# A change to a kernel

A Trainium2 kernel in raw Bass. Each change is traced through the code before it is run; then its result is given, and at the end why.

## The inputs

From the reference program:

~~~python
kernel_name = 'mk_xattn_ffn_d1_seqx_r2_5c1a54'
~~~

The reference program's inputs, by name, type and shape:

~~~text
x: float32 [2, 1024, 2048]
ctx_4096: float32 [2, 2048, 2048]
L0_xattn_x1_scale: float32 [1]
L0_xattn_x1_zp: float32 [1]
L0_xattn_x2_scale: float32 [1]
L0_xattn_x2_zp: float32 [1]
L0_ffn_w_gate: float32 [1024, 2048]
L0_ffn_s_wgate: float32 [1024]
L0_ffn_w_up: float32 [1024, 2048]
L0_ffn_s_wup: float32 [1024]
L0_ffn_w_down: float32 [2048, 1024]
L0_ffn_s_wdown: float32 [2048]
L0_ffn_inv_gate: float32 [2048]
L0_ffn_inv_up: float32 [2048]
L0_ffn_inv_inter: float32 [1024]
~~~

## The kernel

This version passes the check below. Parts that the changes do not touch are left out, as marked.

~~~python
import concourse.bass as bass
from concourse import mybir
from contextlib import ExitStack
EPS = 1e-5
QUANT_FLOOR = 1e-8
INV_QMAX = 1.0 / 127.0
LIMIT = 10.0
CENTRE = 128.0
EXPONENT = 0x7F800000
def build(nc, x, ctx_in, s1_in, z1_in, s2_in, z2_in, w_gate, sw_gate, w_up, sw_up, w_down, sw_down,
          inv_gate, inv_up, inv_inter, out):
    fp32, fp16, bf16 = mybir.dt.float32, mybir.dt.float16, mybir.dt.bfloat16
    u8, i8, u32 = mybir.dt.uint8, mybir.dt.int8, mybir.dt.uint32
    ALU, ACT, AX = mybir.AluOpType, mybir.ActivationFunctionType, mybir.AxisListType
    ds = bass.ds
    B, M, D = x.shape
    I = w_gate.shape[0]
    P = 128
    NT = B * M // P
    TB = NT // B
    KT = D // P
    KI = I // P
    CW = 512
    NCH = D // CW
    BLK = 4
    G1 = NT * NCH
    XR = 6
    CS = 5
    QUADS = B * NCH * 4
    LASTROW = NT // BLK * NCH - 1
# ... lines 31 to 33 left out
    x2_d = nc.dram_tensor("x2_scratch", (NT * P, D), fp32).ap()
    qi_d = nc.dram_tensor("qi_scratch", (NT * P, I), fp16).ap()
    whi_d = nc.dram_tensor("w_hi_scratch", (I, D), fp16).ap()
    wlo_d = nc.dram_tensor("w_lo_scratch", (I, D), fp16).ap()
    rs_d = nc.dram_tensor("row_scales", (2 * I + D,), fp32).ap()
    with ExitStack() as stack:
        base = (nc.sbuf_base + 63) // 64 * 64
        KB = 1024
        def at(name, kb, shape, dt):
            return nc.alloc_sbuf_tensor_at(name, shape, dt, offset=base + int(kb * KB))
        def sem(name):
            return stack.enter_context(nc.semaphore(name))
        slots_c = at("ctx_slots", 0, [P, 8, KT, CW], fp16)
        slots_w = at("gate_up_slots", 0, [P, 8, KT, 2, CW // 2], fp16)
        slots_d = at("down_slots", 0, [P, 8, KI, 2, CW], fp16)
        X = at("x_tiles", 80, [P, XR, D], fp32)
        Z = 128
        cst = at("ctx_stage", Z, [P, 2, 4, CW], fp32)
        cst_more = [at("ctx_stage2", 64, [P, 4, CW], fp32), at("ctx_stage3", 72, [P, 4, CW], fp32)]
        wst = [at("w_stage0", Z + 16, [P, D], fp32), at("w_stage1", Z, [P, D], fp32)]
        whi = [at("w_hi0", Z + 24, [P, D], fp16), at("w_hi1", Z + 8, [P, D], fp16)]
        wlo = [at("w_lo0", Z + 12, [P, D], fp16), at("w_lo1", Z + 74, [P, D], fp16)]
        wjunk = [at("w_abs_junk0", Z + 24, [P, D], bf16), at("w_abs_junk1", Z + 8, [P, D], bf16)]
        q1T = at("q1T", Z + 28, [P, XR, KT, P], fp16)
        colb = at("col_bias", Z + 52, [P, CS, CW], fp32)
        xq = [at("x_q16_even", Z + 62, [P, D], fp16), at("x_q16_odd", Z + 74, [P, D], fp16)]
        xi8 = at("x_i8", Z + 66, [P, D], i8)
        acc = at("ctx_colacc", Z + 68, [P, 4, CW], fp16)
        cu8 = at("ctx_u8", Z + 72, [P, 4, CW], u8)
        swgu_b = at("gate_up_scales_b", Z, [P, 4, CW], fp32)
        gu = at("gate_and_up", Z + 8, [P, 2, CW], fp32)
        invi_b = at("inv_inter_b", Z + 12, [P, I], fp32)
        inter = at("inter_bf16", Z + 24, [P, I], bf16)
        qi8 = at("qi_i8", Z + 24, [P, I], i8)
        qi16 = at("qi_f16", Z + 26, [P, I], fp16)
        QT = [at("qT_even", Z + 28, [P, 2, KT, P], fp16), at("qT_odd", Z + 16, [P, 2, KT, P], fp16)]
# ... lines 70 to 75 left out
        q16 = at("q_f16", Z + 74, [P, D], fp16)
        tmp = at("down_tmp", Z, [P, 4, CW], fp32)
        qiT = at("qiT", Z + 36, [P, XR, KI, P], fp16)
        swd_b = at("down_scale_b", Z + 52, [P, NCH, CW], fp32)
        dst = [at("d_stage0", Z + 62, [P, I], fp32), at("d_stage1", Z + 70, [P, I], fp32)]
        dhi = [at("d_hi0", Z + 66, [P, I], fp16), at("d_hi1", Z + 74, [P, I], fp16)]
# ... lines 82 to 87 left out
        def small(n):
            used[0] += n
            assert used[0] <= 384
            return smalls[:, used[0] - n:used[0]]
# ... lines 92 to 101 left out
        z1c = small(1)
        cbs, rta, rtb = small(1), small(1), small(1)
        sw = small(2 * KI + KT)
        swa = small(2 * KI + KT)
        wsum, wsc, wisc = small(2), small(2), small(1)
        amax, rq = small(1), small(1)
        sgu = small(4)
        si, si_now = small(NT), small(1)
        ps = stack.enter_context(nc.psum_tensor("ps", [P, 8, CW], fp32))
        params_in, sw_in, setup = sem("params_in"), sem("sw_in"), sem("setup")
        scalars_ready, const_ready = sem("scalars_ready"), sem("const_ready")
        x_loaded = [sem(f"x_loaded{i}") for i in range(XR)]
        mv_ready, ln_ready, x_quantised, xq_ready = sem("mv_ready"), sem("ln_ready"), sem("x_quantised"), sem("xq_ready")
        q1t_ready = [sem(f"q1t_ready{i}") for i in range(BLK)]
        x2_stored = [sem(f"x2_stored{i}") for i in range(BLK)]
        c_loaded = [sem(f"c_loaded{i}") for i in range(4)]
        c_quant, c_cast = sem("c_quant"), sem("c_cast")
        acc_step, acc_ready, colsum_done, colbias_ready = sem("acc_step"), sem("acc_ready"), sem("colsum_done"), sem("colbias_ready")
        pe_done, evac_done, xadj_done = sem("pe_done"), sem("evac_done"), sem("xadj_done")
        pool_chain, stats_ready = sem("pool_chain"), sem("stats_ready")
        w_loaded = [sem("w_loaded0"), sem("w_loaded1")]
        hi_moved = [sem("hi_moved0"), sem("hi_moved1")]
        lo_moved = [sem("lo_moved0"), sem("lo_moved1")]
        hi_kept, lo_kept = sem("hi_kept"), sem("lo_kept")
        kept_hi_moved = [sem("kept_hi_moved0"), sem("kept_hi_moved1")]
        kept_lo_moved = [sem("kept_lo_moved0"), sem("kept_lo_moved1")]
        swa_ready = sem("swa_ready")
        wsum_ready, wsc_step, wsc_ready = sem("wsum_ready"), sem("wsc_step"), sem("wsc_ready")
        hi_ready, lo_ready = sem("hi_ready"), sem("lo_ready")
        rs_stored = sem("rs_stored")
        invg_in, invu_in, invi_in = sem("invg_in"), sem("invu_in"), sem("invi_in")
# ... lines 133 to 144 left out
        out_stored = [sem(f"out_stored{s}") for s in range(XR)]
        groups = [(g % BLK, g // BLK) for g in range(16)]
        groups += [(BLK + g // 8 * 2 + g % 2, g % 8 // 2) for g in range(16)]
        groups += [(2 * BLK + g % BLK, g // BLK) for g in range(16)]
        groups += [(3 * BLK + g // 4 * 2 + g % 2, g % 4 // 2) for g in range(8)]
        groups += [(3 * BLK + g % BLK, 2 + g // BLK) for g in range(8)]
        chunk_of = [c + NCH * (m // TB) for m, c in groups]
        last_group = {m: max(g for g in range(G1) if groups[g][0] == m) for m in range(NT)}
        chunk_end = [max(g for g in range(G1) if chunk_of[g] == j) + 1 for j in range(B * NCH)]
        quad_at = {}
        for j, at_groups in ((1, (0, 1, 2, 3)), (2, (4, 5, 6, 7)), (3, (8, 9, 10, 11)), (4, (14, 15, 16, 17)),
                             (5, (26, 28, 29, 30)), (6, (31, 32, 33, 34)), (7, (35, 36, 37, 38))):
            for i, g in enumerate(at_groups):
                quad_at[g] = 4 * j + i
        last_add_at = {0: 0, 4: 1, 8: 2, 12: 3, 18: 4, 31: 5, 35: 6, 39: 7}
        stage_of = [q % 4 if q < 16 else q % 2 for q in range(QUADS)]
        before = [max([p for p in range(q) if stage_of[p] == stage_of[q]], default=None) for q in range(QUADS)]
        stages = [cst[:, 0, :, :], cst[:, 1, :, :]] + [stage[:, :, :] for stage in cst_more]
        def quad_in(q):
            return 16 * sum(stage_of[p] == stage_of[q] for p in range(q + 1))
        colsum_at = {0: 0, 4: 1, 8: 2, 12: 3, 21: 4, 32: 5, 36: 6, 40: 7}
        ln_at = {12: 4, 13: 5, 18: 6, 19: 7, 21: 8, 22: 9, 25: 10, 27: 11, 39: 12, 40: 13, 48: 14, 49: 15}
        PAIR = [(4, 7), (0, 3), (1, 2), (5, 6)]
        jobs = [(k, t) for k in (2, 3) for t in range(4)]
        KEPT = len(jobs)
        jobs += [(1, 2), (1, 3), (0, 2), (0, 3), (0, 0), (0, 1), (1, 0), (1, 1)]
        jobs += [(k, t) for k in range(4, 8) for t in range(4)]
        jobs_until = [max(n for n, job in enumerate(jobs) if job[0] == k) + 1 for k in range(8)]
        NJ = 2 * KI
        def w_rows(n):
            part, t = jobs[n]
            if part >= 4:
                return w_down[((part - 4) * 4 + t) * P:((part - 4) * 4 + t + 1) * P, :]
            return (w_gate, w_up)[part % 2][(part // 2 * 4 + t) * P:(part // 2 * 4 + t + 1) * P, :]
        free_at = {3: chunk_end[3], 7: last_group[11] + 1, 4: chunk_end[4], 0: chunk_end[5], 1: chunk_end[6],
                   2: chunk_end[7], 5: G1, 6: G1}
        kept_at = {4 + 4 * n: n for n in range(KEPT)}
        job_at = {41: 8, 42: 9, 50: 10, 51: 11, 53: 12, 55: 13, 57: 14, 59: 15}
        LO_OF = [1] * KEPT + [n % 2 for n in range(KEPT, NJ - 1)] + [0]
        def moves(n):
            return 16 * ((n - KEPT) // 2 + 1)
        D_SLOT, D_FREE = [4, 0, 3, 1], [1, 2, 2, 3]
        FIRST = XR * NCH
        groups3 = [(g % XR, g // XR) for g in range(FIRST)]
        def halves(ap):
            return ap.rearrange("p (a b) -> p a b", a=2)
        def pair(k):
            a, b = PAIR[k]
            return slots_w[:, a:b + 1:b - a, :, :, :]
        def wait_apart(eng, semaphore, value):
            if not isinstance(value, int):
                value = eng.snap(eng.to_reg(value))
                eng.wait_ge(const_ready, 1)
            eng.wait_ge(semaphore, value)
        block = stack.enter_context(nc.Block())
        @block.sync
        def _(sp):
            def load_x(m):
                if m >= XR:
                    sp.wait_ge(x2_stored[(m - XR) % BLK], 16 * ((m - XR) // BLK + 1))
                sp.dma_start(X[:, m % XR, :], x_f[m * P:(m + 1) * P, :]).then_inc(x_loaded[m % XR], 16)
            def transpose_x(m):
                sp.wait_ge(xq_ready, m + 1)
                if m >= XR:
                    sp.wait_ge(pe_done, last_group[m - XR] + 1)
                sp.dma_start_transpose(q1T[:, m % XR, :, :], xq[m % 2 if m < BLK else 0][:, :]).then_inc(q1t_ready[m % BLK], 16)
            def store_x2(m):
                sp.wait_ge(evac_done, last_group[m] + 1)
                sp.dma_start(x2_d[m * P:(m + 1) * P, :], X[:, m % XR, :]).then_inc(x2_stored[m % BLK], 16)
# ... lines 214 to 222 left out
            def move_w(n, parts=(0, 1)):
                k, t = jobs[n]
                if n < NJ:
                    slot = PAIR[k][t // 2]
                    sp.wait_ge(pe_done, free_at[slot])
                    if slot >= 5:
                        for m in ((10, 11) if slot == 7 else range(NT - BLK, NT)):
                            sp.wait_ge(x2_stored[m % BLK], 16 * (m // BLK + 1))
                    cols = slice(t % 2 * P, (t % 2 + 1) * P)
                    to = [slots_w[:, slot, :, hl, cols] for hl in range(2)]
                    hi, lo = whi[n % 2], wlo[LO_OF[n]]
                else:
                    slot = D_SLOT[k - 4]
                    sp.wait_ge(pe_done, 2 * G1 - 4 + D_FREE[k - 4])
                    to = [slots_d[:, slot, :, hl, t * P:(t + 1) * P] for hl in range(2)]
                    hi, lo = dhi[n % 2], dlo[n % 2]
                if 0 in parts:
                    sp.wait_ge(hi_ready, n + 1)
                    sp.dma_start_transpose(to[0], hi[:, :]).then_inc(hi_moved[n % 2], 16)
                if 1 in parts:
                    sp.wait_ge(lo_ready, n + 1)
                    sp.dma_start_transpose(to[1], lo[:, :]).then_inc(lo_moved[n % 2], 16)
            def keep_w(n, part):
                ready, kept, buf, to = ((hi_ready, hi_kept, whi[0], whi_d), (lo_ready, lo_kept, wlo[1], wlo_d))[part]
                sp.wait_ge(ready, n + 1)
                sp.dma_start(to[n * P:(n + 1) * P, :], buf[:, :]).then_inc(kept, 16)
            def move_kept(n):
                k, t = jobs[n]
                slot = PAIR[k][t // 2]
                sp.wait_ge(pe_done, free_at[slot])
                if slot >= 5:
                    for m in range(NT - BLK, NT):
                        sp.wait_ge(x2_stored[m % BLK], 16 * (m // BLK + 1))
                sp.wait_ge(hi_kept, 16 * KEPT)
                sp.wait_ge(lo_kept, 16 * KEPT)
                cols = slice(t % 2 * P, (t % 2 + 1) * P)
                for hl, (moved, src) in enumerate(((kept_hi_moved, whi_d), (kept_lo_moved, wlo_d))):
                    if n >= 2:
                        sp.wait_ge(moved[n % 2], 16 * (n // 2))
                    sp.dma_start_transpose(slots_w[:, slot, :, hl, cols], src[n * P:(n + 1) * P, :])\
                      .then_inc(moved[n % 2], 16)
            def load_x2_first():
                sp.wait_ge(q1t_ready[(NT - 1) % BLK], 16 * (NT // BLK))
                sp.wait_ge(colsum_done, B * NCH)
                sp.wait_ge(c_cast, QUADS)
                sp.wait_ge(x2_stored[0], 16)
                sp.dma_start(bufA[:, :], x2_d[0:P, :]).then_inc(x2_loaded, 16)
                sp.wait_ge(pe_done, last_group[11] + 1)
                sp.dma_start(invg_b[:, :], inv_gate.partition_broadcast(P)).then_inc(invg_in, 16)
            def load_invu_first():
                sp.wait_ge(xadj_done, G1)
                sp.dma_start(bufB[:, :], inv_up.partition_broadcast(P)).then_inc(invu_first, 16)
            def transpose_q(which, t, s):
                wait_apart(sp, q16_ready[which], t + 1)
                if isinstance(t, int) and t == 0:
                    sp.wait_ge(pe_done, G1 - 3 + which)
                else:
                    wait_apart(sp, pe_done, t * 4 + (G1 - 8 + 3 + which))
                sp.dma_start_transpose(QT[s][:, which, :, :], q16[:, :]).then_inc(qT_ready[which][s], 16)
            def load_x2(t):
                wait_apart(sp, q8_ready[0], t)
                sp.dma_start(bufA[:, :], x2_d[ds(t * P, P), :]).then_inc(x2_loaded, 16)
            def store_qi(t):
                wait_apart(sp, qi16_ready, t + 1)
                sp.dma_start(qi_d[ds(t * P, P), :], qi16[:, :]).then_inc(qi_stored, 16)
            events = []
            for m in range(NT):
                events.append((last_group[m] + 1.3, store_x2, (m,)))
                if m + XR < NT:
                    events.append((last_group[m] + 2.8, load_x, (m + XR,)))
            for g, m in ln_at.items():
                events.append((g + 2.3, transpose_x, (m,)))
            for g, n in job_at.items():
                slot = PAIR[jobs[n][0]][jobs[n][1] // 2]
                events.append((max(g + 1.7, free_at[slot] + (1.5 if slot == 7 else 0) + n * 0.01), move_w, (n, (0,))))
                events.append((max(g + 2.5, free_at[slot] + (1.5 if slot == 7 else 0) + n * 0.01), move_w, (n, (1,))))
            for g, n in kept_at.items():
                events.append((g + 5.35, keep_w, (n, 0)))
                events.append((g + 5.4, keep_w, (n, 1)))
            for n in range(2):
                events.append((62.5 + 0.1 * n, move_kept, (n,)))
            events.append((51.8, load_x2_first, ()))
            events.append((52.4, load_invu_first, ()))
            events.append((60.2, load_x2, (1,)))
            events.append((61.1, transpose_q, (0, 0, 0)))
            events.append((63.0, transpose_q, (1, 0, 0)))
            for _, what, which in sorted(events, key=lambda e: e[0]):
                what(*which)
            sp.wait_ge(pe_done, G1)
            sp.dma_start(invu_b[:, :], inv_up.partition_broadcast(P)).then_inc(invu_in, 16)
            for b in range(2):
                sp.wait_ge(lo_moved[b], moves(NJ - 2 + b))
            sp.dma_start(invi_b[:, :], inv_inter.partition_broadcast(P)).then_inc(invi_in, 16)
            for n in range(2, 4):
                move_kept(n)
            transpose_q(0, 1, 1)
            load_x2(2)
            for n in range(4, KEPT):
                move_kept(n)
            transpose_q(1, 1, 1)
            def position2(t, s):
                store_qi(t - 1)
                transpose_q(0, t + 1, 1 - s)
                if not isinstance(t, int) or t + 2 < NT:
                    load_x2(t + 2)
                transpose_q(1, t + 1, 1 - s)
# ... lines 329 to 336 left out
            def slot3(t):
                return t if t < XR else (t - XR) % 5
            def fetch_qi(t):
                q = slot3(t)
                sp.dma_start_transpose(qiT[:, q, :, :], qi_d[t * P:(t + 1) * P, :]).then_inc(qiT_ready[q], 16)
            def fetch_x2(t):
                q = slot3(t)
                sp.dma_start(X[:, q, :], x2_d[t * P:(t + 1) * P, :]).then_inc(x2r_loaded[q], 16)
            def store_out(t):
                q = slot3(t)
                sp.wait_ge(res_ready, FIRST - XR + t + 1 if t < XR else t * NCH + NCH)
                sp.dma_start(out_f[t * P:(t + 1) * P, :], X[:, q, :]).then_inc(out_stored[q], 16)
            sp.wait_ge(xs_ready[1], NT)
# ... lines 350 to 352 left out
            for n in range(NJ + 4, NJ + 7):
                move_w(n)
            sp.wait_ge(pe_done, 2 * G1)
            for t in range(3):
                fetch_x2(t)
# ... lines 358 to 366 left out
            for t in range(NT):
                store_out(t)
                new = t + XR if t < 5 else t + 5
                if t != 5 and new < NT:
                    sp.wait_ge(out_stored[slot3(t)], 16 * (1 if t < XR else 2))
                    fetch_qi(new)
                    fetch_x2(new)
            for q in range(XR):
                sp.wait_ge(out_stored[q], 16 * sum(slot3(t) == q for t in range(NT)))
        @block.scalar
        def _(act):
            act.preload_act_table(ACT.Silu)
            def load_quad(q):
                j, kq = q // 4, q % 4
                if before[q] is not None:
                    act.wait_ge(c_quant, before[q] + 1)
                act.dma_start(stages[stage_of[q]],
                              ctx_f[j // NCH, :, 4 * kq:4 * kq + 4, (j % NCH) * CW:(j % NCH + 1) * CW])\
                   .then_inc(c_loaded[stage_of[q]], 16)
            def cast_quad(q):
                j, kq = q // 4, q % 4
                act.wait_ge(c_quant, q + 1)
                for new in range(QUADS):
                    if before[new] == q:
                        load_quad(new)
                if j >= CS:
                    act.wait_ge(pe_done, chunk_end[j - CS])
                nc.scalar.activation(slots_c[:, j % CS, 4 * kq:4 * kq + 4, :], cu8[:, :, :], ACT.Copy,
                                     bias=-CENTRE).then_inc(c_cast, 1)
            act.dma_start(qp[:, 2:3], s2_in.partition_broadcast(P)).then_inc(params_in, 16)
            act.dma_start(qp[:, 3:4], z2_in.partition_broadcast(P)).then_inc(params_in, 16)
            for q in range(4):
                load_quad(q)
            def quantise_x(m):
                act.wait_ge(ln_ready, m + 1)
                act.wait_ge(x_loaded[m % XR], 16 * (m // XR + 1))
                if m >= 1:
                    act.wait_ge(xq_ready, m)
                nc.scalar.activation(xi8[:, :], X[:, m % XR, :], ACT.Identity, bias=b1[:, m:m + 1],
                                     scale=a1[:, m:m + 1]).then_inc(x_quantised, 1)
                act.wait_ge(x_quantised, m + 1)
                if m >= 2:
                    old = m - 2 if m <= BLK else m - 1
                    act.wait_ge(q1t_ready[old % BLK], 16 * (old // BLK + 1))
                nc.scalar.activation(xq[m % 2 if m < BLK else 0][:, :], xi8[:, :], ACT.Copy,
                                     accum_out=rowsum[:, m:m + 1]).then_inc(xq_ready, 1)
            def col_bias(j, g):
                act.wait_ge(colsum_done, j + 1)
                if j >= CS:
                    act.wait_ge(xadj_done, chunk_end[j - CS])
                nc.scalar.activation(colb[:, j % CS, :], ps[:, (g + 3) % 8, :], ACT.Identity, bias=0.0,
                                     scale=cbs[:, 0:1]).then_inc(colbias_ready, 1)
            def load_w(n):
                if n == NJ or n == NJ + 1:
                    act.wait_ge(xs_ready[1], NT)
                    act.wait_ge(q8_ready[0], NT)
                    act.wait_ge(qT_ready[1][1], 16 * (NT // 2))
                elif n <= KEPT:
                    if n:
                        act.wait_ge(lo_ready, n)
                elif n == KEPT + 1:
                    act.wait_ge(c_quant, QUADS)
                else:
                    act.wait_ge(lo_ready, n - 1)
                stage = wst[0] if n < KEPT else (wst if n < NJ else dst)[n % 2]
                act.dma_start(stage[:, :], w_rows(n)).then_inc(w_loaded[n % 2], 16)
            def split_abs(n):
                b = n % 2
                s = 0 if n < KEPT else b
                stage, junk = (wst[s], wjunk[s]) if n < NJ else (dst[b], djunk[b])
                act.wait_ge(w_loaded[b], 16 * (n // 2 + 1))
                if 1 <= n <= KEPT:
                    act.wait_ge(hi_kept, 16 * n)
                elif n >= KEPT + 2 and n not in (NJ, NJ + 1):
                    act.wait_ge(hi_moved[b], moves(n - 2))
                nc.scalar.activation(junk[:, :], stage[:, :], ACT.Abs, accum_out=wsum[:, b:b + 1]).then_inc(wsum_ready, 1)
            def split_hi(n):
                b = n % 2
                s = 0 if n < KEPT else b
                stage, hi = (wst[s], whi[s]) if n < NJ else (dst[b], dhi[b])
                act.wait_ge(wsc_ready, n + 1)
                nc.scalar.activation(hi[:, :], stage[:, :], ACT.Identity, bias=0.0,
                                     scale=wsc[:, b:b + 1]).then_inc(hi_ready, 1)
            def split_next(n):
                split_hi(n)
                if n + 1 < len(jobs) and n + 1 != NJ:
                    split_abs(n + 1)
                if n + 2 < len(jobs) and n + 2 not in (NJ, NJ + 1):
                    load_w(n + 2)
            def h_bf16(t, s):
                act.wait_ge(ln_ready, t + (NT + 1))
                if not isinstance(t, int) or t >= 1:
                    act.wait_ge(xs_ready[1], t)
                act.wait_ge(x2_loaded, t * 16 + 16)
                nc.scalar.activation(hb[:, :], bufA[:, :], ACT.Identity, bias=b2[:, s:s + 1],
                                     scale=a2[:, s:s + 1]).then_inc(hb_ready, 1)
            def cast_q(which, t, count, s):
                act.wait_ge(q8_ready[which], t + 1)
                if which == 1:
                    act.wait_ge(qT_ready[0][s], count)
                elif not isinstance(t, int) or t >= 1:
                    act.wait_ge(qT_ready[1][1 - s], count)
                nc.scalar.activation(q16[:, :], q8[:, :], ACT.Copy).then_inc(q16_ready[which], 1)
            act.wait_ge(scalars_ready, 1)
            quantise_x(0)
            cast_quad(0)
            cast_quad(1)
            quantise_x(1)
            cast_quad(2)
            cast_quad(3)
            quantise_x(2)
            quantise_x(3)
            for g in range(G1):
                if g in quad_at:
                    cast_quad(quad_at[g])
                if g in colsum_at:
                    col_bias(colsum_at[g], g)
                if g in ln_at:
                    quantise_x(ln_at[g])
                if g - 3 in kept_at:
                    split_hi(kept_at[g - 3])
                if g - 2 in kept_at:
                    split_abs(kept_at[g - 2])
                if g in kept_at:
                    load_w(kept_at[g])
                if g == 39:
                    load_w(KEPT)
                    load_w(KEPT + 1)
                if g == 40:
                    split_abs(KEPT)
                if g in job_at:
                    split_next(job_at[g])
                if g == 54:
                    h_bf16(0, 0)
                if g == 58:
                    act.wait_ge(lo_moved[1], moves(NJ - 3))
                    cast_q(0, 0, 16, 0)
                if g == 61:
                    cast_q(1, 0, 16, 0)
            h_bf16(1, 1)
            cast_q(0, 1, 16, 1)
            def silu(t, half):
                act.wait_ge(evac_done, t * 4 + (G1 + 2 * half + 1))
                nc.scalar.activation(gu[:, 0, :], gu[:, 0, :], ACT.Silu).then_inc(silu_ready, 1)
            def cast_qi(t):
                act.wait_ge(qi8_ready, t + 1)
                if not isinstance(t, int) or t >= 1:
                    act.wait_ge(qi_stored, t * 16)
                nc.scalar.activation(qi16[:, :], qi8[:, :], ACT.Copy).then_inc(qi16_ready, 1)
            def position(t, s, ahead, count):
                silu(t, 0)
                if ahead:
                    h_bf16(t + 1, 1 - s)
                    cast_q(0, t + 1, count, 1 - s)
                silu(t, 1)
                if ahead:
                    cast_q(1, t + 1, count + (16 if s == 1 else 0), 1 - s)
                cast_qi(t)
            silu(0, 0)
# ... lines 526 to 546 left out
        def _(pool):
            steps = [0]
            def link(ins):
                steps[0] += 1
                ins.then_inc(pool_chain, 1)
                pool.wait_ge(pool_chain, steps[0])
            nc.gpsimd.memset(ones[:, :], 1.0).then_inc(const_ready, 1)
            link(nc.gpsimd.memset(nhalf[:, :], -0.5))
            def load_scales():
                for k in range(4):
                    part = (sw_gate, sw_up)[k % 2][k // 2 * CW:(k // 2 + 1) * CW]
                    pool.dma_start(sw[:, 4 * k:4 * k + 4], part.rearrange("(t p) -> p t", p=P),
                                   allow_slow_non_contiguous=True).then_inc(sw_in, 16)
                pool.dma_start(sw[:, 2 * KI:], sw_down.rearrange("(t p) -> p t", p=P),
                               allow_slow_non_contiguous=True).then_inc(sw_in, 16)
            STORED = [2, 3, 0, 1, 4, 5, 6, 7]
            def store_scales(k):
                pool.wait_ge(swa_ready, jobs_until[k])
                if STORED.index(k):
                    pool.wait_ge(rs_stored, 16 * STORED.index(k))
                pool.dma_start(rs_d[k * CW:(k + 1) * CW].rearrange("(t p) -> p t", p=P), swa[:, 4 * k:4 * k + 4],
                               allow_slow_non_contiguous=True).then_inc(rs_stored, 16)
            def spread_scales(k):
                pool.wait_ge(rs_stored, 16 * (STORED.index(k) + 1))
                if k < 4:
                    pool.wait_ge(lo_ready, NJ)
                    to = swgu_b[:, k, :]
                else:
                    pool.wait_ge(q8_ready[1], NT)
                    to = swd_b[:, k - 4, :]
                pool.dma_start(to, rs_d[k * CW:(k + 1) * CW].partition_broadcast(P)).then_inc(sw_b_in[k], 16)
            def ln1_scalars(m):
                pool.wait_ge(mv_ready, m + 1)
                link(nc.gpsimd.tensor_scalar(ptmp[:, :], mv1[:, 2 * m + 1:2 * m + 2], EPS, None, ALU.add))
                link(nc.gpsimd.tensor_tensor(ptmp[:, :], ptmp[:, :], nhalf[:, :], ALU.pow))
                if m >= 1:
                    pool.wait_ge(ln_ready, m)
                link(nc.gpsimd.tensor_scalar(a1[:, m:m + 1], ptmp[:, :], is1[:, 0:1], None, ALU.mult))
                link(nc.gpsimd.tensor_scalar(pneg[:, :], a1[:, m:m + 1], -1.0, None, ALU.mult))
                nc.gpsimd.tensor_scalar(b1[:, m:m + 1], mv1[:, 2 * m:2 * m + 1], pneg[:, 0:1], z1c[:, 0:1],
                                        ALU.mult, ALU.add).then_inc(ln_ready, 1)
            def adjust(g):
                (m, c), j = groups[g], chunk_of[g]
                if c == 0:
                    pool.wait_ge(xq_ready, m + 1)
                    link(nc.gpsimd.tensor_scalar(rterm[:, m:m + 1], rowsum[:, m:m + 1], rta[:, 0:1], rtb[:, 0:1],
                                                 ALU.mult, ALU.add))
                    link(nc.gpsimd.tensor_scalar(X[:, m % XR, :], X[:, m % XR, :], 1.0, rterm[:, m:m + 1],
                                                 ALU.mult, ALU.add))
                pool.wait_ge(colbias_ready, j + 1)
                part = X[:, m % XR, c * CW:(c + 1) * CW]
                nc.gpsimd.tensor_tensor(part, part, colb[:, j % CS, :], ALU.add).then_inc(xadj_done, 1)
            pool.wait_ge(scalars_ready, 1)
            for m in range(BLK):
# ... lines 601 to 638 left out
            def gate_up_scales():
                for k in STORED[:4]:
                    store_scales(k)
                for k in range(4):
                    spread_scales(k)
                pool.wait_ge(invu_in, 16)
            smooth(1, 1, gate_up_scales)
            with pool.Fori(1, NT // 2) as p:
                for s in range(2):
                    smooth(p * 2 + s, s)
            def residual(g, q, c, buf, count):
                pool.wait_ge(evac_done, g + (2 * G1 + 1))
                pool.wait_ge(x2r_loaded[q], count)
                part = X[:, q, c * CW:(c + 1) * CW]
                nc.gpsimd.tensor_tensor(part, part, tmp[:, buf, :], ALU.add).then_inc(res_ready, 1)
            for k in (4, 5):
                store_scales(k)
# ... lines 656 to 667 left out
        def _(dve):
            n_setup = [0]
            def link(ins):
                n_setup[0] += 1
                ins.then_inc(setup, 1)
                dve.wait_ge(setup, n_setup[0])
# ... lines 674 to 684 left out
            def quant_quad(q):
                dve.wait_ge(c_loaded[stage_of[q]], quad_in(q))
                if q >= 1:
                    dve.wait_ge(c_cast, q)
                nc.vector.tensor_scalar(cu8[:, :, :], stages[stage_of[q]], is2[:, 0:1], qp[:, 3:4],
                                        ALU.mult, ALU.add).then_inc(c_quant, 1)
            def col_add(q):
# ... lines 692 to 700 left out
                else:
                    dve.wait_ge(acc_step, 2 * j + kq - 1)
                    ins = nc.vector.tensor_tensor(acc[:, :, :], acc[:, :, :], part, ALU.add)
                ins.then_inc(acc_ready if kq == 3 else acc_step, 1)
            def row_stats(src, mv, n):
                if not isinstance(n, int) or n >= 1:
                    dve.wait_ge(mv_ready, n)
                for c in range(NCH):
                    ins = nc.vector.bn_stats(stats[:, 6 * c:6 * c + 6], src[:, c * CW:(c + 1) * CW])
                ins.then_inc(stats_ready, 1)
                wait_apart(dve, stats_ready, n + 1)
                nc.vector.bn_aggr(mv, stats[:, :]).then_inc(mv_ready, 1)
            def ln1_stats(m):
                dve.wait_ge(x_loaded[m % XR], 16 * (m // XR + 1))
                row_stats(X[:, m % XR, :], mv1[:, 2 * m:2 * m + 2], m)
            def evacuate(g):
                m, c = groups[g]
                dve.wait_ge(pe_done, g + 1)
                dve.wait_ge(xadj_done, g + 1)
                part = X[:, m % XR, c * CW:(c + 1) * CW]
                nc.vector.scalar_tensor_tensor(part, ps[:, g % 8, :], s12[:, 0:1], part,
                                               ALU.mult, ALU.add).then_inc(evac_done, 1)
            def split_scale(n):
                b, col = n % 2, 4 * jobs[n][0] + jobs[n][1]
                power = wsc[:, b:b + 1]
                dve.wait_ge(wsum_ready, n + 1)
                if n >= 2:
                    dve.wait_ge(lo_ready, n - 1)
                nc.vector.tensor_scalar(power, wsum[:, b:b + 1], 1e-30, None, ALU.max).then_inc(wsc_step, 1)
                dve.wait_ge(wsc_step, 3 * n + 1)
                nc.vector.tensor_scalar(power.bitcast(u32), power.bitcast(u32), EXPONENT, EXPONENT,
                                        ALU.bitwise_and, ALU.bitwise_xor).then_inc(wsc_step, 1)
                dve.wait_ge(wsc_step, 3 * n + 2)
                nc.vector.tensor_scalar(power, power, 8192.0, None, ALU.mult).then_inc(wsc_ready, 1)
                dve.wait_ge(wsc_ready, n + 1)
                if n >= 1:
                    dve.wait_ge(swa_ready, n)
                nc.vector.reciprocal(wisc[:, :], power).then_inc(wsc_step, 1)
                dve.wait_ge(wsc_step, 3 * n + 3)
                nc.vector.tensor_tensor(swa[:, col:col + 1], sw[:, col:col + 1], wisc[:, :], ALU.mult)\
                  .then_inc(swa_ready, 1)
            def split_lo(n):
                b = n % 2
                s = 0 if n < KEPT else b
                stage, hi, lo = (wst[s], whi[s], wlo[LO_OF[n]]) if n < NJ else (dst[b], dhi[b], dlo[b])
                dve.wait_ge(hi_ready, n + 1)
                if n == 0:
                    dve.wait_ge(q1t_ready[BLK - 1], 16)
                elif n < NJ:
                    for m in [m for m in range(n) if LO_OF[m] == LO_OF[n]][-1:]:
                        if m < KEPT:
                            dve.wait_ge(lo_kept, 16 * KEPT if n >= KEPT else 16 * n)
                        else:
                            dve.wait_ge(lo_moved[m % 2], moves(m))
                elif n >= NJ + 2:
                    dve.wait_ge(lo_moved[b], moves(n - 2))
                nc.vector.scalar_tensor_tensor(lo[:, :], stage[:, :], wsc[:, b:b + 1], hi[:, :],
                                               ALU.mult, ALU.subtract).then_inc(lo_ready, 1)
            def split_next(n):
                split_lo(n)
                if n + 1 < len(jobs) and n + 1 != NJ:
                    split_scale(n + 1)
            def quantise(which, t, s, first):
                buf = (bufA, bufB)[which]
                scale = sgu[:, 2 * s + which:2 * s + which + 1]
                dve.wait_ge(xs_ready[which], t + 1)
                nc.vector.tensor_reduce(amax[:, :], buf[:, :], AX.X, ALU.max, apply_absolute_value=True)\
                  .then_inc(q_step, 1)
                dve.wait_ge(q_step, first + 1)
                if not isinstance(t, int) or t >= 2:
                    dve.wait_ge(evac_done, t * 4 + (G1 - 4))
                nc.vector.tensor_scalar(scale, amax[:, :], INV_QMAX, QUANT_FLOOR, ALU.mult, ALU.max).then_inc(q_step, 1)
                dve.wait_ge(q_step, first + 2)
                if which == 1:
                    dve.wait_ge(q8_ready[0], t + 1)
                elif isinstance(t, int) and t == 1:
                    dve.wait_ge(q8_ready[1], 1)
                elif not isinstance(t, int) or t >= 2:
                    dve.wait_ge(qi8_ready, t - 1)
                nc.vector.reciprocal(rq[:, :], scale).then_inc(q_step, 1)
                dve.wait_ge(q_step, first + 3)
                if which == 1:
                    dve.wait_ge(q16_ready[0], t + 1)
                elif not isinstance(t, int) or t >= 1:
                    dve.wait_ge(q16_ready[1], t)
                nc.vector.tensor_scalar(q8[:, :], buf[:, :], rq[:, 0:1], None, ALU.mult).then_inc(q8_ready[which], 1)
            ln1_stats(0)
            quant_quad(0)
# ... lines 789 to 791 left out
            col_add(1)
            quant_quad(3)
            col_add(2)
            ln1_stats(2)
            ln1_stats(3)
            for g in range(G1):
                if g in quad_at:
                    quant_quad(quad_at[g])
                    if quad_at[g] % 4:
                        col_add(quad_at[g] - 1)
                if g in last_add_at:
                    col_add(last_add_at[g] * 4 + 3)
                evacuate(g)
                if g in ln_at:
                    ln1_stats(ln_at[g])
                if g == 6:
                    dve.wait_ge(sw_in, 16 * 5)
                if g - 3 in kept_at:
                    split_lo(kept_at[g - 3])
                if g - 2 in kept_at:
                    split_scale(kept_at[g - 2])
                if g == 40:
                    split_scale(KEPT)
                if g in job_at:
                    split_next(job_at[g])
                if g == 53:
                    dve.wait_ge(x2_loaded, 16)
                    row_stats(bufA, mv2[:, 0:2], NT)
                if g == 57:
                    quantise(0, 0, 0, 0)
                if g == 59:
                    quantise(1, 0, 0, 3)
            def ln2_stats(t, s):
                dve.wait_ge(x2_loaded, t * 16 + 16)
                row_stats(bufA, mv2[:, 2 * s:2 * s + 2], t + NT)
            def evac_gate(t, s, half):
                if half == 1:
                    dve.wait_ge(ev_step, t * STEPS + 2)
                elif not isinstance(t, int) or t >= 1:
                    dve.wait_ge(qi8_ready, t)
                dve.wait_ge(pe_done, t * 4 + (G1 + 2 * half + 1))
                if isinstance(t, int) and t == 0:
                    dve.wait_ge(sw_b_in[2 * half], 16)
                nc.vector.scalar_tensor_tensor(gu[:, 0, :], ps[:, 4 * s + 2 * half, :], sgu[:, 2 * s:2 * s + 1],
                                               swgu_b[:, 2 * half, :], ALU.mult, ALU.mult)\
                  .then_inc(evac_done, 1)
            STEPS = 7
            def evac_up(t, s, half):
                first = t * STEPS + 2 * half
                dve.wait_ge(pe_done, t * 4 + (G1 + 2 * half + 2))
                if isinstance(t, int) and t == 0:
                    dve.wait_ge(sw_b_in[2 * half + 1], 16)
# ... lines 844 to 850 left out
                if half == 0 and (not isinstance(t, int) or t >= 1):
                    dve.wait_ge(qi16_ready, t)
                nc.vector.tensor_scalar(inter[:, half * CW:(half + 1) * CW], gu[:, 0, :], LIMIT, -LIMIT,
                                        ALU.min, ALU.max).then_inc(ev_step, 1)
            def quant_inter(t, q_steps, q_readers):
# ... lines 856 to 870 left out
            def position(t, s, ahead):
                evac_gate(t, s, 0)
                if ahead:
                    ln2_stats(t + 1, 1 - s)
                evac_up(t, s, 0)
                if ahead:
                    quantise(0, t + 1, 1 - s, t * 7 + 6)
                evac_gate(t, s, 1)
                if ahead:
                    quantise(1, t + 1, 1 - s, t * 7 + 9)
                evac_up(t, s, 1)
                quant_inter(t, t * 7 + (13 if ahead else 7), t + (2 if ahead else 1))
            ln2_stats(1, 1)
            quantise(0, 1, 1, 6)
# ... lines 885 to 909 left out
            quant_inter(NT - 1, (NT - 1) * 7 + 7, NT)
            def down(g, t, c, buf, bank):
                dve.wait_ge(pe_done, g + (2 * G1 + 1))
                if not isinstance(g, int) or g >= 4:
                    dve.wait_ge(res_ready, g - 3)
                nc.vector.scalar_tensor_tensor(tmp[:, buf, :], ps[:, bank, :],
                                               si[:, ds(t, 1)], swd_b[:, c, :], ALU.mult, ALU.mult).then_inc(evac_done, 1)
# ... lines 917 to 928 left out
        def _(pe):
            def group1(bank, qslot, slot):
                for k in range(KT):
                    last = nc.tensor.matmul(ps[:, ds(bank, 1), :], q1T[:, qslot, k, :],
                                            slots_c[:, ds(slot, 1), k, :], start=(k == 0), stop=(k == KT - 1))
                last.then_inc(pe_done, 1)
            def colsum(chunk, bank):
                pe.wait_ge(acc_ready, chunk + 1)
                for q in range(4):
                    last = nc.tensor.matmul(ps[:, ds(bank, 1), :], ones[:, :], acc[:, q, :],
                                            start=(q == 0), stop=(q == 3))
                last.then_inc(colsum_done, 1)
# ... lines 941 to 955 left out
            def two_tiles(first, m, chunk, bank):
                for i in range(2):
                    pe.wait_ge(evac_done, first + (i - 7))
                    pe.wait_ge(q1t_ready[(m + i) % BLK], 16 * (m // BLK) + 16)
                    group1(bank + i, (m + i) % XR, chunk % CS)
# ... lines 961 to 982 left out
            def part_ready(k):
                for b in range(2):
                    if jobs_until[k] <= KEPT:
                        pe.wait_ge(kept_hi_moved[b], 8 * jobs_until[k])
                        pe.wait_ge(kept_lo_moved[b], 8 * jobs_until[k])
                    else:
                        pe.wait_ge(hi_moved[b], 8 * (jobs_until[k] - KEPT))
                        pe.wait_ge(lo_moved[b], 8 * (jobs_until[k] - KEPT))
            with pe.Fori(0, NT // 2) as p:
                for s in range(2):
                    t = p * 2 + s
                    for part in range(4):
                        which, weights = part % 2, pair(part)
                        part_ready(part)
                        pe.wait_ge(qT_ready[which][s], p * 16 + 16)
                        pe.wait_ge(evac_done, t * 4 + (G1 - 8 + part + 1))
                        for k in range(KT):
                            for hl in range(2):
                                last = nc.tensor.matmul(halves(ps[:, 4 * s + part, :]), QT[s][:, which, k, :],
                                                        weights[:, :, k, hl, :],
                                                        start=(k == 0 and hl == 0), stop=(k == KT - 1 and hl == 1))
                        last.then_inc(pe_done, 1)
            def group3(bank, q, c):
                for k in range(KI):
                    for hl in range(2):
                        last = nc.tensor.matmul(ps[:, bank, :], qiT[:, q, k, :], slots_d[:, D_SLOT[c], k, hl, :],
                                                start=(k == 0 and hl == 0), stop=(k == KI - 1 and hl == 1))
                last.then_inc(pe_done, 1)
            for g in range(FIRST):
                m, c = groups3[g]
# ... lines 1013 to 1024 left out
_INS = ['x', 'ctx_4096', 'L0_xattn_x1_scale', 'L0_xattn_x1_zp', 'L0_xattn_x2_scale', 'L0_xattn_x2_zp',
        'L0_ffn_w_gate', 'L0_ffn_s_wgate', 'L0_ffn_w_up', 'L0_ffn_s_wup', 'L0_ffn_w_down', 'L0_ffn_s_wdown',
        'L0_ffn_inv_gate', 'L0_ffn_inv_up', 'L0_ffn_inv_inter']
def kernel(**inputs):
# ... lines 1029 to 1034 left out
    for name in _INS:
        a = _np.ascontiguousarray(inputs[name])
        arrays[f"in_{name}"] = a
        args.append(nc.dram_tensor(f"in_{name}", a.shape, _mybir.dt.from_np(a.dtype), kind="ExternalInput").ap())
    out = nc.dram_tensor("out_x", inputs["x"].shape, _mybir.dt.float32, kind="ExternalOutput").ap()
# ... lines 1040 to 1043 left out
~~~

## The check

Each version is built for the chip and then run in the instruction-level simulator with its race detector on. The run must end, and the outputs must be finite and agree with the reference within bounds. A version can fail by a data race, a semaphore race, a deadlock, NaN or inf, wrong values, a read of memory that it has not written, or a refusal by the build. The simulator fills memory that was never written with NaN and refuses most reads of bytes that still belong to an earlier tile.

## Change 1, to the kernel above

~~~diff
--- before.py
+++ after.py
@@ -49,7 +49,8 @@
         X = at("x_tiles", 80, [P, XR, D], fp32)
         Z = 128
         cst = at("ctx_stage", Z, [P, 2, 4, CW], fp32)
-        cst_more = [at("ctx_stage2", 64, [P, 4, CW], fp32), at("ctx_stage3", 72, [P, 4, CW], fp32)]
+        cst_more = [at("ctx_stage2", 64, [P, 4, CW], fp32), at("ctx_stage3", 72, [P, 4, CW], fp32),
+                    at("ctx_stage4", 48, [P, 4, CW], fp32), at("ctx_stage5", 56, [P, 4, CW], fp32)]
         wst = [at("w_stage0", Z + 16, [P, D], fp32), at("w_stage1", Z, [P, D], fp32)]
         whi = [at("w_hi0", Z + 24, [P, D], fp16), at("w_hi1", Z + 8, [P, D], fp16)]
         wlo = [at("w_lo0", Z + 12, [P, D], fp16), at("w_lo1", Z + 74, [P, D], fp16)]
@@ -114,7 +115,7 @@
         mv_ready, ln_ready, x_quantised, xq_ready = sem("mv_ready"), sem("ln_ready"), sem("x_quantised"), sem("xq_ready")
         q1t_ready = [sem(f"q1t_ready{i}") for i in range(BLK)]
         x2_stored = [sem(f"x2_stored{i}") for i in range(BLK)]
-        c_loaded = [sem(f"c_loaded{i}") for i in range(4)]
+        c_loaded = [sem(f"c_loaded{i}") for i in range(6)]
         c_quant, c_cast = sem("c_quant"), sem("c_cast")
         acc_step, acc_ready, colsum_done, colbias_ready = sem("acc_step"), sem("acc_ready"), sem("colsum_done"), sem("colbias_ready")
         pe_done, evac_done, xadj_done = sem("pe_done"), sem("evac_done"), sem("xadj_done")
@@ -157,13 +158,13 @@
             for i, g in enumerate(at_groups):
                 quad_at[g] = 4 * j + i
         last_add_at = {0: 0, 4: 1, 8: 2, 12: 3, 18: 4, 31: 5, 35: 6, 39: 7}
-        stage_of = [q % 4 if q < 16 else q % 2 for q in range(QUADS)]
+        stage_of = [q % 4 if q < 16 else q % 2 if q < 24 else (0, 1, 4, 5)[q % 4] for q in range(QUADS)]
         before = [max([p for p in range(q) if stage_of[p] == stage_of[q]], default=None) for q in range(QUADS)]
         stages = [cst[:, 0, :, :], cst[:, 1, :, :]] + [stage[:, :, :] for stage in cst_more]
         def quad_in(q):
             return 16 * sum(stage_of[p] == stage_of[q] for p in range(q + 1))
         colsum_at = {0: 0, 4: 1, 8: 2, 12: 3, 21: 4, 32: 5, 36: 6, 40: 7}
-        ln_at = {12: 4, 13: 5, 18: 6, 19: 7, 21: 8, 22: 9, 25: 10, 27: 11, 39: 12, 40: 13, 48: 14, 49: 15}
+        ln_at = {12: 4, 13: 5, 19: 6, 20: 7, 22: 8, 23: 9, 28: 10, 29: 11, 38: 12, 39: 13, 49: 14, 50: 15}
         PAIR = [(4, 7), (0, 3), (1, 2), (5, 6)]
         jobs = [(k, t) for k in (2, 3) for t in range(4)]
         KEPT = len(jobs)
@@ -178,8 +179,8 @@
             return (w_gate, w_up)[part % 2][(part // 2 * 4 + t) * P:(part // 2 * 4 + t + 1) * P, :]
         free_at = {3: chunk_end[3], 7: last_group[11] + 1, 4: chunk_end[4], 0: chunk_end[5], 1: chunk_end[6],
                    2: chunk_end[7], 5: G1, 6: G1}
-        kept_at = {4 + 4 * n: n for n in range(KEPT)}
-        job_at = {41: 8, 42: 9, 50: 10, 51: 11, 53: 12, 55: 13, 57: 14, 59: 15}
+        kept_at = {10 + 4 * n: n for n in range(KEPT)}
+        job_at = {44: 8, 45: 9, 51: 10, 52: 11, 54: 12, 56: 13, 58: 14, 60: 15}
         LO_OF = [1] * KEPT + [n % 2 for n in range(KEPT, NJ - 1)] + [0]
         def moves(n):
             return 16 * ((n - KEPT) // 2 + 1)
@@ -242,10 +243,6 @@
                 if 1 in parts:
                     sp.wait_ge(lo_ready, n + 1)
                     sp.dma_start_transpose(to[1], lo[:, :]).then_inc(lo_moved[n % 2], 16)
-            def keep_w(n, part):
-                ready, kept, buf, to = ((hi_ready, hi_kept, whi[0], whi_d), (lo_ready, lo_kept, wlo[1], wlo_d))[part]
-                sp.wait_ge(ready, n + 1)
-                sp.dma_start(to[n * P:(n + 1) * P, :], buf[:, :]).then_inc(kept, 16)
             def move_kept(n):
                 k, t = jobs[n]
                 slot = PAIR[k][t // 2]
@@ -296,9 +293,6 @@
                 slot = PAIR[jobs[n][0]][jobs[n][1] // 2]
                 events.append((max(g + 1.7, free_at[slot] + (1.5 if slot == 7 else 0) + n * 0.01), move_w, (n, (0,))))
                 events.append((max(g + 2.5, free_at[slot] + (1.5 if slot == 7 else 0) + n * 0.01), move_w, (n, (1,))))
-            for g, n in kept_at.items():
-                events.append((g + 5.35, keep_w, (n, 0)))
-                events.append((g + 5.4, keep_w, (n, 1)))
             for n in range(2):
                 events.append((62.5 + 0.1 * n, move_kept, (n,)))
             events.append((51.8, load_x2_first, ()))
@@ -380,6 +374,8 @@
                 j, kq = q // 4, q % 4
                 if before[q] is not None:
                     act.wait_ge(c_quant, before[q] + 1)
+                elif q >= 16:
+                    act.wait_ge(pe_done, chunk_end[3])
                 act.dma_start(stages[stage_of[q]],
                               ctx_f[j // NCH, :, 4 * kq:4 * kq + 4, (j % NCH) * CW:(j % NCH + 1) * CW])\
                    .then_inc(c_loaded[stage_of[q]], 16)
@@ -430,6 +426,11 @@
                     act.wait_ge(lo_ready, n - 1)
                 stage = wst[0] if n < KEPT else (wst if n < NJ else dst)[n % 2]
                 act.dma_start(stage[:, :], w_rows(n)).then_inc(w_loaded[n % 2], 16)
+            def keep_w(n):
+                act.wait_ge(hi_ready, n + 1)
+                act.dma_start(whi_d[n * P:(n + 1) * P, :], whi[0][:, :]).then_inc(hi_kept, 16)
+                act.wait_ge(lo_ready, n + 1)
+                act.dma_start(wlo_d[n * P:(n + 1) * P, :], wlo[1][:, :]).then_inc(lo_kept, 16)
             def split_abs(n):
                 b = n % 2
                 s = 0 if n < KEPT else b
@@ -483,16 +484,21 @@
                     col_bias(colsum_at[g], g)
                 if g in ln_at:
                     quantise_x(ln_at[g])
+                if g == 32:
+                    load_quad(26)
+                    load_quad(27)
                 if g - 3 in kept_at:
                     split_hi(kept_at[g - 3])
                 if g - 2 in kept_at:
                     split_abs(kept_at[g - 2])
+                if g - 4 in kept_at:
+                    keep_w(kept_at[g - 4])
                 if g in kept_at:
                     load_w(kept_at[g])
-                if g == 39:
+                if g == 42:
                     load_w(KEPT)
                     load_w(KEPT + 1)
-                if g == 40:
+                if g == 43:
                     split_abs(KEPT)
                 if g in job_at:
                     split_next(job_at[g])
@@ -804,13 +810,13 @@
                 evacuate(g)
                 if g in ln_at:
                     ln1_stats(ln_at[g])
-                if g == 6:
+                if g == 12:
                     dve.wait_ge(sw_in, 16 * 5)
                 if g - 3 in kept_at:
                     split_lo(kept_at[g - 3])
                 if g - 2 in kept_at:
                     split_scale(kept_at[g - 2])
-                if g == 40:
+                if g == 43:
                     split_scale(KEPT)
                 if g in job_at:
                     split_next(job_at[g])
~~~

### Trace

1. The hunks, in order.
 - `cst_more` gains `ctx_stage4` at 48 KB and `ctx_stage5` at 56 KB.
 - `c_loaded` grows from 4 to 6 semaphores.
 - `stage_of` uses stages (0, 1, 4, 5) for quads 24 to 31. `ln_at` moves the tiles: 6 to 19, 7 to 20, 8 to 22, 9 to 23, 10 to 28, 11 to 29, 12 to 38, 13 to 39, 14 to 49, 15 to 50.
 - `kept_at` starts at 10. `job_at` becomes 44, 45, 51, 52, 54, 56, 58, 60.
 - `keep_w` and its events leave the SP queue.
 - `load_quad` gains a wait on `pe_done` for a first-use stage with q >= 16.
 - `keep_w` becomes an ACT function, called at `g - 4 in kept_at`. ACT issues `load_quad(26)` and `load_quad(27)` at g == 32. The `KEPT` loads move to 42 and its abs to 43.
 - DVE: the `sw_in` wait moves to 12 and `split_scale(KEPT)` to 43.

2. Sizes. The `groups` list has 64 entries and `G1 = NT * NCH`. The list names m 0 to 15 and c 0 to 3, so NT = 16, NCH = 4, D = 2048, KT = 16, and B = 2 with TB = 8. The jobs give KI = 8 and NJ = 16. One `slots_c` slot is 16*512*2 bytes = 16 KB, so slot 3 is 48 to 64 KB. Each new stage is 4*512*4 = 8 KB, and the two fill slot 3 exactly.

3. Do the new stages overwrite live context? Slot 3 holds chunk j = 3 only, since 5, 6 and 7 map to slots 0, 1 and 2. Chunk 3 is c = 3 with m < 8, and its last group is 31, so `chunk_end[3]` = 32. `before[26]` and `before[27]` are None, so `act.wait_ge(pe_done, chunk_end[3])` waits for 32. PE is then done reading slot 3. Closed.

4. Is each of the eight late quads loaded once, with a matching count? `before` gives 24 after 22, 25 after 23, 28 after 24, 29 after 25, 30 after 26 and 31 after 27, all issued by `cast_quad`. Quads 26 and 27 come from g == 32, before DVE needs them at 33 and 34. `quad_in(26)` = 16 and `quad_in(30)` = 32 on `c_loaded[4]`. Load 30 is issued only after `c_quant` 27, so the two loads are never in flight together.

5. Do weights land in slot 3 too early? Jobs 8 and 9 are (1,2) and (1,3), with slot `PAIR[1][1]` = 3. `move_w(8)` waits `hi_ready` 9. `split_hi(8)` runs on ACT at g 44, after `load_w(9)` at g 42, which has `act.wait_ge(c_quant, QUADS)`. The last stage read is therefore over. Closed by that wait.

6. The kept chain for n = 0: load at 10, abs at 12, hi at 13, `keep_w(0)` at 14, then `load_w(1)` at 14. `keep_w` waits `hi_ready` 1 and `lo_ready` 1. DVE does `split_lo(0)` at 13. `split_abs(1)` waits `hi_kept` 16, and `split_lo(1)` waits `lo_kept` 16. For n = 7: load 38, abs 40, hi 41, keep 42, and `load_w(8)` at 42 waits `lo_ready` 8. `split_abs(8)` at 43 waits `hi_kept` 128, issued at 42. Each count has one DMA in flight. The scratch readers wait `hi_kept` and `lo_kept` at 16*8, so moving the stores to ACT loses no order.

7. Jobs 8 and 9. ACT at 45 reaches `split_abs(10)`, which waits `hi_moved[0]` 16. SP issues that move at event 44 + 1.7 = 45.7. Before it stands `store_x2(8)` at 45.3, needing `evac_done` 45, and DVE evacuates 44 before its `split_next(8)`. No cycle there.

8. X tiles against their loads and transposes. `last_group` is 12 to 15 for tiles 0 to 3, 22, 23, 30, 31 for 4 to 7, 44 to 47 for 8 to 11, and 60 to 63 for 12 to 15. `load_x(6)` is at 14.8 and used at 19. `load_x(10)` is at 24.8 and used at 28. `load_x(12)` is at 32.8 and used at 38. `load_x(14)` is at 46.8 and used at 49. The transposes sit at g + 2.3: tile 6 at 21.3 for group 24, tile 8 at 24.3 for group 32, tile 12 at 40.3 for group 48. All of these precede their readers.

9. The last trips: tile 14 at 49 + 2.3 = 51.3, tile 15 at 50 + 2.3 = 52.3. Does any SP event before 52.3 need tile 15? `events.append((51.8, load_x2_first, ()))` is not moved. Its first line is `sp.wait_ge(q1t_ready[(NT - 1) % BLK], 16 * (NT // BLK))`, that is `q1t_ready[3]` >= 64.

10. Who raises `q1t_ready[3]`? Only `transpose_x(m)` with m % 4 = 3, by 16 each: tiles 3, 7, 11 and 15. Tiles 3, 7 and 11 give 48. The remaining 16 come from `transpose_x(15)`. The list is traced by `sorted(events, key=lambda e: e[0])`, so the SP stream has the wait at 51.8 and the transpose at 52.3 behind it. In the earlier version tile 15 was at g 49, event 51.3, ahead of 51.8. That order is now reversed.

11. Can something else release it? SP is one instruction stream, and the wait stands in front of the instruction that would meet it. Lines 214 to 222 are not shown, but the exact total of 64 leaves room for no other source. PE then stalls at the first group of m = 15: groups 48 to 53 are (12,0), (13,0), (12,1), (13,1), (14,0), (15,0), so at group 53, or at the tile pair that holds it. DVE, ACT and Pool stall behind it.

12. Remaining places. `split_scale(8)` at 43 and `split_abs(8)` at 43 pair up. `split_lo(9)` waits `lo_kept` 128 through `LO_OF` 1 and m = 7. `sw_in` at 12 precedes the first `split_scale` at 12, since it stands earlier in that trip. The new DMAs on ACT are plain copies between DRAM and SBUF, legal for its queue. No race is found before the stall.

13. Weighing: the slot 3 reuse and the moved stores are ordered. The self-blocking wait on SP holds on every schedule, with `q1t_ready[3]` stuck at 48 against 64. The forecast is a hang in the first phase.

Verdict before the run: it deadlocks (chance of passing: 3 in 100).

### Result

The version deadlocked.

~~~text
DeadlockException: Deadlock detected!
simulate(): machine quiescent with 9 timeline(s) still parked — deadlock:
  Core 0: SP waits for an instruction of its own.
  The program has branches, so an instruction said to be still to come may never run.
  Core 0: SP is stuck at I-209 (EventSemaphore, just before kernel.py:266): q1t_ready3 (Sem118) is 48 and must be >= 64. SP I-216 (DmaTransposeAnt, kernel.py:211) would add 16, but comes 5 instructions after this wait, on the same engine.
  Core 0: ACT is stuck at I-1042 (Activation, kernel.py:443): hi_moved0 (Sem142) is 16 and must be >= 32. SP I-223 (DmaTransposeAnt, kernel.py:242) would add 16, but comes 9 instructions after I-209, where SP is stuck; 10 more instructions would add to it.
  Core 0: PL is stuck at I-1722 (TensorScalarPtr, kernel.py:615): mv_ready (Sem111) is 16 and must be >= 17. DVE I-2729 (BNStatsAggregate, kernel.py:718) would add 1, but comes 14 instructions after I-2708, where DVE is stuck; 5 more instructions would add to it.
  Core 0: DVE is stuck at I-2708 (EventSemaphore, just before kernel.py:735): wsum_ready (Sem153) is 12 and must be >= 13. ACT I-1042 (Activation, kernel.py:443) would add 1, but ACT is stuck at it; 19 more instructions would add to it.
  Core 0: PE is stuck at I-6808 (FusedRegOps, just before kernel.py:938): q1t_ready3 (Sem118) is 
~~~

## Trying a fix

Step 10 found this fault: SP parks in `load_x2_first` with `q1t_ready3` at 48 against 64, and the missing 16 is SP's own I-216, 5 instructions later. A repair that moves the load must trace it after event 52.3 yet before move 10 at 52.7; event 52.35 does, ahead of `load_invu_first`.

~~~diff
--- before.py
+++ after.py
@@ -296,5 +296,5 @@
             for n in range(2):
                 events.append((62.5 + 0.1 * n, move_kept, (n,)))
-            events.append((51.8, load_x2_first, ()))
+            events.append((52.35, load_x2_first, ()))
             events.append((52.4, load_invu_first, ()))
             events.append((60.2, load_x2, (1,)))
~~~

Tile 15's transpose at 52.3 now precedes the wait. DVE needs `x2_loaded` only at g 53, and ACT's wait for `hi_moved0` 32 is met by the move at 52.7. The new risk is `load_invu_first` at 52.4 needing `xadj_done` 64 before that move; Pool, already at `mv_ready` 17, has likely finished the adjustments. Jobs 12 to 15 trace without a cycle, but left-out buffer layouts might hide a race behind the old stall. Chance of passing: 86 in 100.

The patched version passed the check.

The run confirms that placing `load_x2_first` behind tile 15's transpose cures the fault and keeps the whole change; it was not run on a chip. The load gives up its place before that transpose. "yet before move 10 at 52.7" is no requirement: by the printed lines the load can stand anywhere up to `move_w(12, (1,))` at 56.5, whose `lo_ready` 13 DVE raises behind its `x2_loaded` wait. The forecast's view of Pool's adjustments guessed at left-out lines. The risk that it calls new does not come from the patch: change 1 had already put `load_invu_first` at 52.4 ahead of move 10 at 52.7.

## Why change 1 failed

An engine cannot pass its own wait to reach the increment that meets it; the code and the message give this rule. Before the change, 51.3 < 51.8 kept tile 15's transpose ahead of the wait in the sorted SP stream. A chip would hang too; the Trainium skill, in "Debugging Trainium Hangs", lists unsatisfiable semaphore waits as a cause of hangs (not run).

The trace in hindsight. The forecast was right and by the real cause. Steps 9 and 10 decided it. Step 11 is false in "DVE, ACT and Pool stall behind it", meaning PE: ACT is held by `hi_moved[0]` >= 32, whose transpose sits behind SP's wait, DVE by ACT's `wsum_ready` 13, and Pool by DVE's `mv_ready` 17. Step 11 also touched left-out lines, but the message names the source of the missing 16. The first run stopped here, yet the patched version keeps the slot 3 stages and the ACT-side `keep_w` and passes, so the closings of steps 3 to 7 stand in the simulator.

To carry over. When an entry of a schedule table moves and each engine's stream is sorted by computed positions, check the position of every event on that queue, the hard-coded ones included, that waits for what the moved entry signals, whether directly or through another engine.
